# A change to a kernel

A Trainium2 kernel in raw Bass. Each change is traced through the code before it is run; then its result is given, and at the end why.

## The inputs

From the reference program:

~~~python
kernel_name = 'mk_seq_postln_d1_jaxref_r8_72d564'
_drawn_inputs = setup_inputs
def setup_inputs(seed: int=0):
    np.random.seed(seed)
    _w = jnp.asarray
    def _L0_attn_setup():
        import jax, jax.numpy as jnp
        import numpy as np
        EMBED_DIM = 256
        NUM_HEADS = 16
        HEAD_DIM = EMBED_DIM // NUM_HEADS
        BASE = 10000.0
        def rotate_half(x):
            half = x.shape[-1] // 2
            x1, x2 = (x[..., :half], x[..., half:])
            return jnp.concatenate([-x2, x1], axis=-1)
        def apply_rope(x, base=BASE):
            S, Dh = (x.shape[-2], x.shape[-1])
            inv_freq = 1.0 / base ** (jnp.arange(0, Dh, 2, dtype=jnp.float32) / Dh)
            t = jnp.arange(S, dtype=jnp.float32)
            freqs = jnp.einsum('i,j->ij', t, inv_freq)
            emb = jnp.concatenate([freqs, freqs], axis=-1)
            return x * jnp.cos(emb) + rotate_half(x) * jnp.sin(emb)
        key = jax.random.key(seed)
        ks = jax.random.split(key, 9)
        B, S, D = (2, 256, EMBED_DIM)
        xavier = lambda k, shape: jax.random.uniform(k, shape, jnp.float32, -1.0, 1.0) * float(np.sqrt(6.0 / (shape[0] + shape[1])))
        return {'x': jax.random.normal(ks[0], (B, S, D), jnp.float32), 'q_w': xavier(ks[1], (D, D)), 'k_w': xavier(ks[2], (D, D)), 'v_w': xavier(ks[3], (D, D)), 'q_b': jnp.zeros((D,), jnp.float32), 'k_b': jnp.zeros((D,), jnp.float32), 'v_b': jnp.zeros((D,), jnp.float32), 'out_w': xavier(ks[4], (D, D)), 'out_b': jnp.zeros((D,), jnp.float32)}
    _L0_attn_in = _L0_attn_setup()
    def _L0_ffn_setup():
        import jax, jax.numpy as jnp
        import numpy as np
        B, S, H, E, I, TOPK = (1, 128, 256, 16, 128, 2)
        SCALE = 1.0
        key = jax.random.key(seed)
        k0, k1, k2, k3 = jax.random.split(key, 4)
        hidden_states = jax.random.normal(k0, (B, S, H), dtype=jnp.float32)
        gate_w = jax.random.normal(k1, (E, H), dtype=jnp.float32) * 0.02
        gate_up_proj = jax.random.normal(k2, (E, H, 2 * I), dtype=jnp.float32) / np.sqrt(H)
        down_proj = jax.random.normal(k3, (E, I, H), dtype=jnp.float32) / np.sqrt(I)
        return {'hidden_states': hidden_states, 'gate_w': gate_w, 'gate_up_proj': gate_up_proj, 'down_proj': down_proj}
    _L0_ffn_in = _L0_ffn_setup()
    _d = {'L0_attn_x': _L0_attn_in['x'], 'L0_attn_q_w': _L0_attn_in['q_w'], 'L0_attn_k_w': _L0_attn_in['k_w'], 'L0_attn_v_w': _L0_attn_in['v_w'], 'L0_attn_q_b': _L0_attn_in['q_b'], 'L0_attn_k_b': _L0_attn_in['k_b'], 'L0_attn_v_b': _L0_attn_in['v_b'], 'L0_attn_out_w': _L0_attn_in['out_w'], 'L0_attn_out_b': _L0_attn_in['out_b'], 'L0_ffn_gate_w': _L0_ffn_in['gate_w'], 'L0_ffn_gate_up_proj': _L0_ffn_in['gate_up_proj'], 'L0_ffn_down_proj': _L0_ffn_in['down_proj']}
    _x0 = _d['L0_attn_x']
    _d['L0_attn_x'] = jax.random.normal(jax.random.fold_in(jax.random.key(seed), 1), (16, 256, 256), dtype=_x0.dtype)
    del _x0
    return _d
def setup_inputs(seed=0):
    import zlib
    import numpy as np
    out = dict(_drawn_inputs(seed))
    spreads = {'L0_attn_q_b': (0.0, 0.1),
     'L0_attn_k_b': (0.0, 0.1),
     'L0_attn_v_b': (0.0, 0.1),
     'L0_attn_out_b': (0.0, 0.1)}
    factors = {}
    for name, (base, spread) in spreads.items():
        noise = np.random.default_rng([zlib.crc32(name.encode()), seed]).standard_normal(out[name].shape)
        drawn = base * np.exp(spread * noise) if base else spread * noise
        out[name] = jnp.asarray(drawn.astype(out[name].dtype))
    for name, factor in factors.items():
        out[name] = (out[name] * factor).astype(out[name].dtype)
    return out
~~~

## The kernel

This version passes the check below. Parts that the changes do not touch are left out, as marked.

~~~python
from contextlib import ExitStack
import concourse.bass as bass
import numpy as np
from concourse import mybir
ALU = mybir.AluOpType
ACT = mybir.ActivationFunctionType
AX = mybir.AxisListType
F32 = mybir.dt.float32
BF16 = mybir.dt.bfloat16
F16 = mybir.dt.float16
I32 = mybir.dt.int32
U32 = mybir.dt.uint32
P = 128
B, S, D = 16, 256, 256
H, DH = 16, 16
E, I, TOPK = 16, 128, 2
TOK = B * S
TILES = TOK // P
KC = D // P
ST = S // P
EPS = 1e-5
SCALE = float(DH) ** -0.5
NBLK = (TOK * TOPK + E * (P - 1)) // P
NBLK += NBLK % 2
CAP = TOK + P
DEAD = NBLK - TOK * TOPK // P
SLOTS = E * CAP + DEAD * P
ROW = D + 2
GT = 4
GROUPS = TILES // GT
WARM_UP = 8
QROWS = 6 * DH
SROWS = QROWS + 2
CONST = {}
# ... lines 35 to 39 left out
NCONST = _at
UNITS = [
# ... lines 42 to 48 left out
    (7, "pv2", 3),
]
NAMES = [u[1] for u in UNITS]
LAG = {u[1]: u[2] for u in UNITS}
BANK = {name: n % 2 for n, name in enumerate(NAMES)}
MAXLAG = 6
ITERATIONS = B + MAXLAG
ROUTE_STEPS = 6
TABLE_STEPS, TURN_STEPS, WEIGHT_STEPS = 13, 14, 19
LOADS = [(0, GT // 2), (GT // 2, GT)] + [(t, t + GT) for t in range(GT, TILES, GT)]
def runs(i, lag):
    return 0 <= i - lag < B
def build(nc, x, xT, wqkT, wvT, woT, gateT, bqk, bv, bo, gup, down, const, pads, out):
    x_t = x.rearrange("(t p) d -> p t d", p=P)
    out_t = out.rearrange("(t p) d -> p t d", p=P)
    xT_c = xT.rearrange("(c p) t -> p c t", p=P)
    xs_dram = nc.dram_tensor("xs_dram", (SLOTS, ROW), F32).ap()
    ys_dram = nc.dram_tensor("ys_dram", (TOK * TOPK + (E + DEAD) * P, D), F32).ap()
    ys_t = ys_dram[0:TOK * TOPK].rearrange("(t p k) d -> p t (k d)", p=P, k=TOPK)
    with ExitStack() as ctx:
        def sb(name, shape, dt=F32):
            return ctx.enter_context(nc.sbuf_tensor(name, shape, dt))
        def sem(name):
            return ctx.enter_context(nc.semaphore(name))
        cst = sb("cst", [P, NCONST])
        def c(name):
            a, b = CONST[name]
            return cst[:, a:b]
        before16 = sb("before16", [P, P], F16)
        ones16 = sb("ones16", [P, P], F16)
        half_neg = sb("half_neg", [P, GT])
# ... lines 80 to 91 left out
        planes = sb("planes", [P, 2, 4, 3, S], BF16)
        stacks = sb("stacks", [P, 3, 2, H, S], BF16)
        V = sb("V", [P, 2, ST, H, 32])
# ... lines 95 to 110 left out
        x1 = sb("x1", [P, TILES, ROW])
# ... lines 112 to 123 left out
        w_sum = sb("w_sum", [P, 2, TILES])
        wgu = sb("wgu", [P, KC, E, 2 * I])
        late = stacks[:].rearrange("p a b h t -> p (a b h t)").bitcast(F32)
        wgu_flat = wgu[:].rearrange("p c e f -> p c (e f)")
        wdn_flat = late[:, E * D:2 * E * D]
        wdn = wdn_flat.rearrange("p (e h) -> p e h", e=E)
        answers = [flat.rearrange("p (g a n) -> p g a n", g=GROUPS // 2, a=GT)
                   for flat in (wgu[:].rearrange("p c e f -> p (c e f)"), late[:, 0:2 * E * D])]
        probs_f = probs[:].rearrange("p a b s -> p (a b s)")
        o = probs_f[:, 0:2 * GT * D].rearrange("p (u a h) -> p u a h", u=2, a=GT)
        planes_f = planes[:].rearrange("p u c l t -> p (u c l t)").bitcast(F32)
        z = planes_f[:, 0:2 * GT * D].rearrange("p (u a h) -> p u a h", u=2, a=GT)
        yb = planes_f[:, 2 * GT * D:2 * GT * D + 4 * D].rearrange("p (a h) -> p a h", a=4)
        V_f = V[:].rearrange("p u t h j -> p (u t h j)")
        xgT = V_f[:, 0:2 * D].rearrange("p (u c t) -> p u c t", u=2, c=KC)
        sg = V_f[:, 2 * D:2 * D + 2 * I].rearrange("p (u i) -> p u i", u=2)
        inter = V_f[:, 2 * D + 2 * I:2 * D + 4 * I].rearrange("p (u i) -> p u i", u=2)
        interT = V_f[:, 2 * D + 4 * I:2 * D + 6 * I].rearrange("p (u t) -> p u t", u=2)
        diag_homes = (late[:, 2 * E * D:3 * E * D], rope_a[:].rearrange("p c t -> p (c t)"),
                      rope_b[:].rearrange("p c t -> p (c t)"), outT[:].rearrange("p u g t -> p (u g t)"))
        diags = [home[:, n * P:(n + 1) * P] for home in diag_homes for n in range(home.shape[1] // P)]
        xg = probs_f[:, 0:8 * ROW].rearrange("p (a h) -> p a h", a=8)
        count_f = sb("count_f", [P, E])
        blocks_i = sb("blocks_i", [P, 2, E], I32)
        blocks_f = sb("blocks_f", [P, 4, E])
        below = attn[:].rearrange("p t d -> p (t d)")[:, 0:E * E].rearrange("p (e f) -> p e f", e=E)
        tab_f = sb("tab_f", [P, 5])
        tab_i = sb("tab_i", [1, 2, P], I32)
        pad_i = sb("pad_i", [1, E], I32)
        turn16 = sb("turn16", [P, P], F16)
        expert_of = xb[:, 0, 0:P]
        answer_i = sb("answer_i", [P, 4], I32)
        y_f = y[:].rearrange("p t d -> p (t d)")
        z_stats = y_f[:, 0:2 * GT * 6].rearrange("p (u a n) -> p u a n", u=2, a=GT)
        z_moments = y_f[:, 2 * GT * 6:2 * GT * 8].rearrange("p (u a n) -> p u a n", u=2, a=GT)
        z_var, z_shift, z_rs = (y_f[:, 2 * GT * n:2 * GT * (n + 1)].rearrange("p (u a) -> p u a", u=2) for n in (8, 9, 10))
        ps_score = ctx.enter_context(nc.psum_tensor("ps_score", [P, 2, 4, S], F32))
        ps_max = ctx.enter_context(nc.psum_tensor("ps_max", [P, 2, ST, S], F32))
        ps_unit = ctx.enter_context(nc.psum_tensor("ps_unit", [P, 2, 512], F32))
        sums = ([ps_score[:, a, 2 * n, :] for a in range(2) for n in range(2)] + [ps_max[:, a, 0, :] for a in range(2)]
                + [ps_unit[:, a, 0:D] for a in range(2)])
        s_const, s_wqk, s_w, s_experts = (sem("const_loaded"), sem("qk_weights_loaded"), sem("weights_loaded"),
                                          sem("experts_loaded"))
        s_setup, s_setup_pool = sem("setup_vector"), sem("setup_pool")
        s_xqk = [sem(f"xT_qk_loaded{u}") for u in range(2)]
        s_xv = [sem(f"xT_v_loaded{u}") for u in range(2)]
        s_xn = sem("xn_loaded")
        s_stack = [sem(f"stack_loaded{u}") for u in range(3)]
        s_mrows = [sem(f"max_rows_loaded{g}") for g in range(2)]
        filled = {n: sem(f"filled_{n}") for n in NAMES}
# ... lines 174 to 189 left out
        s_of, s_answer = sem("experts_spread"), sem("answer_rows_known")
        s_pad, s_padded, s_be = sem("pad_rows_known"), sem("pad_rows_written"), sem("block_table_ready")
        s_weight = sem("top_weights_step")
        s_xg = [sem(f"rows_loaded{u}") for u in range(8)]
        s_xt, s_xte = sem("block_xT_filled"), sem("block_xT_emptied")
        s_gu, s_sg, s_in = sem("gate_up_filled"), sem("gate_silu_done"), sem("inter_done")
        s_it, s_ite = sem("interT_filled"), sem("interT_emptied")
        s_y, s_ye = sem("block_y_filled"), sem("block_y_emptied")
        s_ys = [sem(f"block_y_written{u}") for u in range(4)]
        s_yt = [sem(f"answers_loaded{n}") for n in range(len(LOADS))]
        s_warm = sem("silu_table_loaded")
        s_diag, s_sum, s_z = sem("weight_diagonals"), sem("answers_summed"), sem("z_with_x1")
        s_zs, s_zm, s_zv, s_zr, s_zf, s_o = (sem("z_stats"), sem("z_moments"), sem("z_var_eps"), sem("z_rstd"),
                                             sem("z_shift"), sem("out_done"))
        s_out = [sem(f"out_written{u}") for u in range(2)]
        def unit(name, dt=F32):
            bank = ps_unit[:, BANK[name], :]
            return bank if dt == F32 else bank.bitcast(dt)
        def wait_bank(pe, i, name):
            n = NAMES.index(name)
            for back in range(1, len(UNITS) * (MAXLAG + 2)):
                m = n - back
                turn = i + (m // len(UNITS))
                other = NAMES[m % len(UNITS)]
# ... lines 214 to 219 left out
                            pe.wait_ge(emptied[other], b + 1)
                    return
        def is_filled(engine, b, name):
            engine.wait_ge(filled[name], b + 1)
        def was_emptied(engine, b, name):
            engine.wait_ge(emptied[name], b + 1)
        N_W_DMA = 5
        STACK_DMAS = 24
        WGU_AT = (0, 0, 4, 5)
        STACK_AT = (0, 3 * DH, 5 * DH)
        ROPE = 5
        HALF = DH // 2
        X = AX.X
        block = ctx.enter_context(nc.Block())
        @block.sync
        def _(sp):
            sp.dma_start(xT_qk[:, 0], xT_c[:, :, 0:S]).then_inc(s_xqk[0], 16)
            sp.dma_start(wqk[:], wqkT.rearrange("(c p) n -> p c n", p=P)).then_inc(s_wqk, 16)
            sp.dma_start(bqk_sb[:], bqk).then_inc(s_wqk, 16)
            sp.dma_start(cst[:], const).then_inc(s_const, 16)
            for dst, src in ((wv[:], wvT.rearrange("(c p) n -> p c n", p=P)),
                             (wo[:], woT.rearrange("(c p) n -> p c n", p=P)),
                             (gw[:], gateT.rearrange("(c p) n -> p c n", p=P)), (bv_cols, bv.rearrange("(c p) n -> p c n", p=P)), (bo_sb[:], bo)):
                sp.dma_start(dst, src).then_inc(s_w, 16)
            def stack_plane(b, j, l):
                sp.wait_ge(s_high[j], b + 1)
                if l:
                    sp.wait_ge(s_rope[j], ROPE * b + 3 + l)
                for half in range(2):
                    for n in range(3 - l):
                        at = (STACK_AT[l] + n * DH if j else STACK_AT[n] + l * DH) + half * HALF
                        sp.dma_start(stacks[at:at + HALF, b % 3, j], planes[:, b % 2, 2 * j + half, l, :]
                                     ).then_inc(s_stack[b % 3], 16)
            for i in range(ITERATIONS):
                u = i % 2
                if runs(i + 1, 0):
                    if i >= 1:
                        sp.wait_ge(filled["qk1"], i)
                    sp.dma_start(xT_qk[:, 1 - u], xT_c[:, :, (i + 1) * S:(i + 2) * S]).then_inc(s_xqk[1 - u], 16)
                if runs(i, 1):
                    if i >= 3:
# ... lines 261 to 286 left out
            for e in range(0, E, 2):
                at = sp.value_load(pad_i[0:1, e:e + 1], min_val=0, max_val=E * CAP)
                sp.dma_start(xs_dram[bass.ds(at, P), :], pads[e * P:(e + 1) * P, :]).then_inc(s_padded, 16)
            def load(b):
                u8 = b % 8
                at = sp.value_load(tab_i[0:1, 1, b:b + 1], min_val=0, max_val=SLOTS - P)
                if b >= 8:
                    sp.wait_ge(s_xt, b - 7)
                    sp.wait_ge(s_answer, b - 7)
                sp.dma_start(xg[:, u8, :], xs_dram[bass.ds(at, P), :]).then_inc(s_xg[u8], 16)
            sp.wait_ge(s_be, 1)
            sp.wait_ge(s_padded, 16 * (E + 1))
            sp.wait_ge(s_scat, 16 * TOPK * TILES)
            for b in range(NBLK):
                load(b)
            sp.wait_ge(s_y, NBLK)
            for u in range(4):
                sp.wait_ge(s_ys[u], 16 * NBLK // 4)
            for n, (a, b) in enumerate(LOADS):
                g = a // GT
                sp.dma_start(answers[g % 2][:, g // 2, a - GT * g:b - GT * g], ys_t[:, a:b, :]).then_inc(s_yt[n], 16)
            for g in range(GROUPS - 1):
                sp.wait_ge(s_o, GT * g + GT)
                sp.dma_start(out_t[:, GT * g:GT * g + GT, :], o[:, g % 2]).then_inc(s_out[g % 2], 16)
            for n in range(0, GT, 2):
                t = TILES - GT + n
                sp.wait_ge(s_o, t + 2)
                sp.dma_start(out_t[:, t:t + 2, :], o[:, 1, n:n + 2]).then_inc(s_out[1], 16)
            sp.wait_ge(s_out[0], 16 * GROUPS // 2)
            sp.wait_ge(s_out[1], 16 * (GROUPS // 2 - 1 + GT // 2))
        @block.gpsimd
        def _(pool):
            pool.memset(half_neg[:], -0.5).then_inc(s_setup_pool, 1)
            pool.memset(V[:], 0.0).then_inc(s_setup_pool, 1)
            pool.wait_ge(s_setup_pool, 2)
            pool.memset(V[:, :, :, :, DH:DH + 1], 1.0).then_inc(s_setup_pool, 1)
            pool.wait_ge(s_const, 16)
            pool.tensor_copy(x1[:, :, D], c("answer")).then_inc(s_setup_pool, 1)
            pool.tensor_copy(running16[:, 0], c("first")).then_inc(s_running, 1)
            def running_sums(b):
                pool.wait_ge(s_chosen, b + 1)
                for t in range(ST):
                    n = ST * b + t
                    pool.wait_ge(s_running, n + 1)
                    pool.tensor_tensor(running16[:, n + 1], running16[:, n], chosen16[:, b % 2, t],
                                       ALU.add).then_inc(s_running, 1)
            def place_rows(b, t):
                pool.wait_ge(s_slot, b + 1)
                pool.wait_ge(s_first, b + 1)
                for k in range(TOPK):
                    pool.indirect_dma_start(out=xs_dram,
                                            out_offset=bass.IndirectOffsetOnAxis(ap=slot_i[:, ST * b + t, k:k + 1], axis=0),
                                            in_=x1[:, ST * b + t, :], in_offset=None).then_inc(s_scat, 16)
            def turn(b, j):
                two = slice(2 * j, 2 * j + 2)
                pool.wait_ge(s_swap[j], 2 * b + 2)
                pool.tensor_tensor(rope_b[:, two], rope_b[:, two], c("sin").rearrange("p (c t) -> p c t", c=2),
                                   ALU.mult).then_inc(s_rope[j], 1)
                pool.wait_ge(s_cos[j], 2 * b + 2)
                pool.wait_ge(s_rope[j], ROPE * b + 1)
                pool.tensor_tensor(rope_a[:, two], rope_a[:, two], rope_b[:, two], ALU.add).then_inc(s_rope[j], 1)
            def split(b, j):
                two = slice(2 * j, 2 * j + 2)
                pool.wait_ge(s_high[j], b + 1)
                pool.tensor_tensor(rope_b[:, two], rope_a[:, two], planes[:, b % 2, two, 0], ALU.subtract).then_inc(s_rope[j], 1)
                pool.wait_ge(s_rope[j], ROPE * b + 3)
                pool.tensor_scalar(planes[:, b % 2, two, 1], rope_b[:, two], 1.0, 0.0, ALU.mult, ALU.add).then_inc(s_rope[j], 1)
                pool.wait_ge(s_rope[j], ROPE * b + 4)
                pool.tensor_tensor(planes[:, b % 2, two, 2], rope_b[:, two], planes[:, b % 2, two, 1],
                                   ALU.subtract).then_inc(s_rope[j], 1)
            def residual(b):
                pool.wait_ge(s_xn, 16 * b + 16)
                if b >= 1:
                    pool.wait_ge(emptied["op"], b)
                else:
                    pool.wait_ge(s_bo, 1)
                pool.tensor_tensor(xb[:], xn[:], bo_sb[:].unsqueeze(1).to_broadcast([P, ST, D]),
                                   ALU.add).then_inc(s_xb, 1)
            def scale_and_shift(b):
                pool.wait_ge(s_mom, ST * b + ST)
                pool.tensor_scalar(vareps[:], moments[:, :, 1], 1.0, EPS, ALU.mult, ALU.add).then_inc(s_ve, 1)
                if b >= 1:
                    pool.wait_ge(s_x1, ST * b)
                pool.tensor_scalar(shift[:], moments[:, :, 0], -1.0, 0.0, ALU.mult, ALU.add).then_inc(s_ve, 1)
                pool.wait_ge(s_ve, 2 * b + 2)
                pool.tensor_tensor(rstd[:], vareps[:], half_neg[:, 0:ST], ALU.pow).then_inc(s_rstd, 1)
                pool.wait_ge(s_rstd, b + 1)
                pool.tensor_tensor(shift[:], shift[:], rstd[:], ALU.mult).then_inc(s_shift, 1)
            for i in range(ITERATIONS):
                if runs(i, 1):
# ... lines 377 to 391 left out
                if runs(i, 0):
                    turn(i, 1)
            for b in range(NBLK):
                u4 = b % 4
                pool.wait_ge(s_answer, b + 1)
                pool.wait_ge(s_ye, b + 1)
                pool.indirect_dma_start(out=ys_dram,
                                        out_offset=bass.IndirectOffsetOnAxis(ap=answer_i[:, u4:u4 + 1], axis=0),
                                        in_=yb[:, u4, :], in_offset=None).then_inc(s_ys[u4], 16)
            for g in range(GROUPS):
                u = g % 2
                pool.wait_ge(s_zm, GT * g + GT)
                if g >= 2:
                    pool.wait_ge(s_o, GT * (g - 1))
                pool.tensor_scalar(z_var[:, u], z_moments[:, u, :, 1], 1.0, EPS, ALU.mult, ALU.add).then_inc(s_zv, 1)
                pool.tensor_scalar(z_shift[:, u], z_moments[:, u, :, 0], -1.0, 0.0, ALU.mult, ALU.add).then_inc(s_zv, 1)
                pool.wait_ge(s_zv, 2 * g + 2)
                pool.tensor_tensor(z_rs[:, u], z_var[:, u], half_neg[:], ALU.pow).then_inc(s_zr, 1)
                pool.wait_ge(s_zr, g + 1)
                pool.tensor_tensor(z_shift[:, u], z_shift[:, u], z_rs[:, u], ALU.mult).then_inc(s_zf, 1)
        @block.scalar
        def _(act):
            def empty(b, name, dst, src):
                is_filled(act, b, name)
                nc.scalar.copy(dst, src).then_inc(emptied[name], 1)
            def exp(b, pair):
                slot = pair % 4
                act.wait_ge(s_score, 8 * b + pair + 1)
                if pair >= 4:
                    act.wait_ge(filled[f"pv{(pair - 4) // 2}"], b + 1)
                elif b >= 1:
                    act.wait_ge(filled[f"pv{(pair + 4) // 2}"], b)
                nc.scalar.activation(probs[:, slot], ps_score[:, pair % 2], ACT.Exp, scale=SCALE).then_inc(s_exp, 1)
            def exchange(b, j):
                act.wait_ge(s_cos[j], 2 * b + 2)
                if b >= 1:
                    act.wait_ge(s_rope[j], ROPE * b)
                for half in range(2):
                    n = 2 * j + half
                    nc.scalar.activation(rope_b[:, 2 * j + 1 - half, :], unit(f"qk{j}")[:, half * S:half * S + S],
                                         ACT.Identity, bias=bqk_sb[:, n:n + 1]).then_inc(s_swap[j], 1)
            def high_plane(b, j):
                act.wait_ge(s_rope[j], ROPE * b + 2)
                if b >= 2:
                    act.wait_ge(s_stack[(b - 2) % 3], 16 * STACK_DMAS * ((b - 2) // 3 + 1))
                two = slice(2 * j, 2 * j + 2)
                nc.scalar.copy(planes[:, b % 2, two, 0], rope_a[:, two]).then_inc(s_high[j], 1)
            def maxima_twice(b, g):
                act.wait_ge(s_red, 16 * b + 8 * g + 8)
                nc.scalar.copy(max_twice[:, :, g].rearrange("p t (l h) -> p t l h", l=2),
                               negmax[:, :, g].unsqueeze(2).to_broadcast([P, ST, 2, 8])).then_inc(s_twice, 1)
            def maxima_high(b, g):
                is_filled(act, b, f"mt{g}")
                nc.scalar.copy(max_hi[:, g, :], unit(f"mt{g}")[0:16, 0:S]).then_inc(s_mhi, 1)
            def maxima_rows(b, g):
                was_emptied(act, b, f"mt{g}")
                act.dma_start(stacks[QROWS:SROWS, b % 3, 0, 8 * g:8 * g + 8, :], mT[:, g, :]).then_inc(s_mrows[g], 16)
            def v_out(b):
                if b >= 2:
                    act.wait_ge(filled["pv3"], b - 1)
                empty(b, "vv", V[:, b % 2, :, :, 0:DH], unit("vv").rearrange("p (t h d) -> p t h d", t=ST, h=H))
            def pv_out(b, g):
                if b >= 2:
                    act.wait_ge(filled["tr1"], b - 1)
                empty(b, f"pv{g}", outT[:, b % 2, g, :], unit(f"pv{g}")[:, 0:S])
            def turned_out(b, name, dst):
                empty(b, name, dst, unit(name).rearrange("p (c t) -> p c t", c=KC))
            def normalise(b):
                act.wait_ge(s_shift, b + 1)
                for t in range(ST):
                    nc.scalar.activation(x1[:, ST * b + t, 0:D], y[:, t, :], ACT.Identity, scale=rstd[:, t:t + 1],
                                         bias=shift[:, t:t + 1]).then_inc(s_x1, 1)
            def exp_of_logits(b):
                is_filled(act, b, "lg")
                if b >= 1:
                    act.wait_ge(s_route, ROUTE_STEPS * (b - 1) + 1)
                nc.scalar.activation(sig[:], unit("lg")[:, 0:ST * E].rearrange("p (t e) -> p t e", t=ST),
                                     ACT.Exp, scale=-1.0).then_inc(emptied["lg"], 1)
            def first_expert(b):
                act.wait_ge(s_route, ROUTE_STEPS * b + 5)
                nc.scalar.copy(x1[:, ST * b:ST * b + ST, D + 1], best_i[:, :, 0]).then_inc(s_first, 1)
            for i in range(ITERATIONS):
                for step in range(8):
# ... lines 475 to 514 left out
                    elif step == 7:
# ... lines 516 to 521 left out
                        if runs(i, 5):
                            first_expert(i - 5)
            nc.scalar.activation(sg[:, 0, 0:1], half_neg[:, 0:1], ACT.Silu).then_inc(s_warm, 1)
            act.wait_ge(s_warm, 1)
            act.wait_ge(s_pad, 1)
            for e in range(1, E, 2):
                at = act.value_load(pad_i[0:1, e:e + 1], min_val=0, max_val=E * CAP)
                act.dma_start(xs_dram[bass.ds(at, P), :], pads[e * P:(e + 1) * P, :]).then_inc(s_padded, 16)
            def xT_out(b, u):
                act.wait_ge(s_xt, b + 1)
                if b >= 2:
                    act.wait_ge(s_gu, b - 1)
                nc.scalar.copy(xgT[:, u].rearrange("p c t -> p (c t)"), ps_score[:, 0, 2 * u, :]).then_inc(s_xte, 1)
            def silu(b, u):
                act.wait_ge(s_gu, b + 1)
                if b >= 2:
                    act.wait_ge(s_in, b - 1)
                nc.scalar.activation(sg[:, u, :], ps_score[:, 1, 2 * u, 0:P], ACT.Silu).then_inc(s_sg, 1)
            def blk(k):
                if k < NBLK:
                    xT_out(k, k % 2)
                if k >= 1:
                    silu(k - 1, (k - 1) % 2)
            def diagonal(n):
                t, k = n // TOPK, n % TOPK
                nc.scalar.activation(diags[n], c("ident"), ACT.Identity, scale=w_top[:, k, t:t + 1]).then_inc(s_diag, 1)
            act.wait_ge(s_table, WEIGHT_STEPS)
            for k in range(NBLK + 1):
                blk(k)
                if 2 <= k < 2 + TOPK * TILES:
                    diagonal(k - 2)
            for t in range(TILES):
                g, m, u = t // GT, t % GT, t // GT % 2
                act.wait_ge(s_zf, g + 1)
                if m == 0 and g >= 2:
                    act.wait_ge(s_out[u], 8 * (g - u))
                nc.scalar.activation(o[:, u, m, :], z[:, u, m, :] if t % 2 else sums[t % 8], ACT.Identity,
                                     scale=z_rs[:, u, m:m + 1], bias=z_shift[:, u, m:m + 1]).then_inc(s_o, 1)
        @block.vector
        def _(dve):
            V_ = nc.vector
            V_.memset(ones16[:], 1.0).then_inc(s_setup, 1)
            pair = float(np.array([0x3F803F80], np.uint32).view(np.float32)[0])
            k_rows = stacks[QROWS:P, :, 1].rearrange("p a h t -> p a (h t)").bitcast(F32)
            V_.memset(k_rows, pair).then_inc(s_setup, 1)
            dve.wait_ge(s_const, 16)
            V_.tensor_copy(before16[:], c("before")).then_inc(s_setup, 1)
# ... lines 569 to 571 left out
            def reduce_head(b, h):
                dve.wait_ge(s_max, 16 * b + h + 1)
                if b >= 1 and h % 8 == 0:
                    dve.wait_ge(s_twice, 2 * (b - 1) + h // 8 + 1)
                V_.tensor_reduce(negmax[:, :, h // 8, h % 8], ps_max[:, h % 2], X, ALU.max, negate=True).then_inc(s_red, 1)
            def turn_cos(b, j):
                is_filled(dve, b, f"qk{j}")
                if b >= 1:
                    dve.wait_ge(s_rope[j], ROPE * (b - 1) + 3)
                for half in range(2):
                    n = 2 * j + half
                    V_.scalar_tensor_tensor(out=rope_a[:, n, :], in0=unit(f"qk{j}")[:, half * S:half * S + S],
                                            scalar=bqk_sb[:, n:n + 1], in1=c("cos"), op0=ALU.add,
                                            op1=ALU.mult).then_inc(s_cos[j], 1)
            def maxima_split(b, g):
                name = f"mt{g}"
                dve.wait_ge(s_mhi, 2 * b + g + 1)
                if b >= 1:
                    dve.wait_ge(s_mrows[g], 16 * b)
                V_.scalar_tensor_tensor(out=mT[:, g, :], in0=max_hi[:, g, :], scalar=c("lower")[0:16, :],
                                        in1=unit(name)[0:16, 0:S], op0=ALU.mult, op1=ALU.add).then_inc(emptied[name], 1)
            def weigh(b, t):
                name = f"tr{t}"
                is_filled(dve, b, name)
                sums = unit(name).rearrange("p (h j) -> p h j", j=32)
                V_.reciprocal(inv[:, t, :], sums[:, :, DH:DH + 1].rearrange("p h j -> p (h j)")).then_inc(s_inv, 1)
                dve.wait_ge(s_inv, ST * b + t + 1)
                V_.tensor_tensor(attn[:, t].rearrange("p (h d) -> p h d", h=H), sums[:, :, 0:DH],
                                 inv[:, t, :].unsqueeze(2).to_broadcast([P, H, DH]), ALU.mult).then_inc(emptied[name], 1)
            def add_residual(b):
                is_filled(dve, b, "op")
                dve.wait_ge(s_xb, b + 1)
                if b >= 1:
                    dve.wait_ge(s_x1, ST * b)
                V_.tensor_tensor(y[:], unit("op").rearrange("p (t d) -> p t d", t=ST), xb[:],
                                 ALU.add).then_inc(emptied["op"], 1)
            def statistics(b):
                was_emptied(dve, b, "op")
                for t in range(ST):
                    V_.bn_stats(stats[:, t, :], y[:, t, :]).then_inc(s_stats, 1)
                for t in range(ST):
                    dve.wait_ge(s_stats, ST * b + t + 1)
                    V_.bn_aggr(moments[:, t, :], stats[:, t, :]).then_inc(s_mom, 1)
            def slots(b):
                is_filled(dve, b, "ps")
                V_.tensor_tensor(placed[:], unit("ps")[:, 0:ST * E].rearrange("p (t e) -> p t e", t=ST)
                                 .unsqueeze(2).to_broadcast([P, ST, TOPK, E]), picked[:], ALU.mult).then_inc(emptied["ps"], 1)
                was_emptied(dve, b, "ps")
                V_.tensor_reduce(slot_i[:, ST * b:ST * b + ST, :], placed[:], X, ALU.max).then_inc(s_slot, 1)
            def order_of_chances(b):
                dve.wait_ge(emptied["lg"], b + 1)
                V_.tensor_scalar(odds[:], sig[:], -1.0, -1.0, ALU.mult, ALU.add).then_inc(s_route, 1)
            def best_chances(b):
                dve.wait_ge(s_route, ROUTE_STEPS * b + 1)
                for t in range(ST):
                    V_.max(best[:, ST * b + t, :], odds[:, t, :]).then_inc(s_route, 1)
            def best_experts(b):
                dve.wait_ge(s_route, ROUTE_STEPS * b + 3)
                if b >= 1:
                    dve.wait_ge(s_first, b)
                for t in range(ST):
                    V_.max_index(best_i[:, t, :], best[:, ST * b + t, :], odds[:, t, :]).then_inc(s_route, 1)
            def pick(b):
                dve.wait_ge(s_route, ROUTE_STEPS * b + 5)
                V_.tensor_tensor(picked[:], c("expert").unsqueeze(1).unsqueeze(1).to_broadcast([P, ST, TOPK, E]),
                                 best_i[:, :, 0:TOPK].unsqueeze(3).to_broadcast([P, ST, TOPK, E]),
                                 ALU.is_equal).then_inc(s_route, 1)
            def choose(b):
                dve.wait_ge(s_route, ROUTE_STEPS * b + 6)
                if b >= 2:
                    dve.wait_ge(filled["ps"], b - 1)
                    dve.wait_ge(s_running, ST * (b - 1) + 1)
                V_.tensor_tensor(chosen16[:, b % 2], picked[:, :, 0], picked[:, :, 1], ALU.add).then_inc(s_chosen, 1)
# ... lines 645 to 686 left out
            def done(ins):
                table_steps[0] += 1
                ins.then_inc(s_table, 1)
                dve.wait_ge(s_table, table_steps[0])
# ... lines 691 to 706 left out
            done(V_.tensor_scalar(turn16[:], c("ident"), tab_f[:, 4:5], None, ALU.mult))
# ... lines 708 to 717 left out
            def gated(b, u):
                dve.wait_ge(s_sg, b + 1)
                if b >= 2:
                    dve.wait_ge(s_it, b - 1)
                V_.tensor_tensor(inter[:, u, :], ps_score[:, 1, 2 * u, I:2 * I], sg[:, u, :], ALU.mult).then_inc(s_in, 1)
            def interT_out(b, u):
                dve.wait_ge(s_it, b + 1)
                if b >= 2:
                    dve.wait_ge(s_y, b - 1)
                V_.tensor_copy(interT[:, u, :], ps_max[:, u, 0, 0:P]).then_inc(s_ite, 1)
            def answer_rows(b):
                u8, u4 = b % 8, b % 4
                dve.wait_ge(s_xg[u8], 2 * (b - u8) + 16)
                if b >= 4:
                    dve.wait_ge(s_ys[u4], 4 * (b - u4))
                V_.scalar_tensor_tensor(out=answer_i[:, u4:u4 + 1], in0=xg[:, u8, D + 1:D + 2],
                                        scalar=expert_of[:, b:b + 1], in1=xg[:, u8, D:D + 1],
                                        op0=ALU.is_equal, op1=ALU.add).then_inc(s_answer, 1)
            def y_out(b):
                u, u4 = b % 2, b % 4
                dve.wait_ge(s_y, b + 1)
                if b >= 4:
                    dve.wait_ge(s_ys[u4], 4 * (b - u4))
                V_.tensor_copy(yb[:, u4, :], ps_unit[:, u, 0:D]).then_inc(s_ye, 1)
            for k in range(NBLK + 3):
                if 0 <= k - 2 < NBLK:
                    interT_out(k - 2, k % 2)
                if 0 <= k - 1 < NBLK:
                    gated(k - 1, (k - 1) % 2)
                if k >= 3:
                    answer_rows(k - 3)
                    y_out(k - 3)
            for t in range(TILES):
                g, m, u = t // GT, t % GT, t // GT % 2
                dve.wait_ge(s_sum, t + 1)
                if t % 2:
                    V_.tensor_tensor(z[:, u, m, :], sums[t % 8], x1[:, t, 0:D], ALU.add).then_inc(s_z, 1)
                    dve.wait_ge(s_z, t // 2 + 1)
                V_.bn_stats(z_stats[:, u, m, :], z[:, u, m, :] if t % 2 else sums[t % 8]).then_inc(s_zs, 1)
                dve.wait_ge(s_zs, t + 1)
                V_.bn_aggr(z_moments[:, u, m, :], z_stats[:, u, m, :]).then_inc(s_zm, 1)
        @block.tensor
        def _(pe):
            T = nc.tensor
            ident = c("ident")
            def scores(b, pair):
                if pair % 4 == 0:
                    pe.wait_ge(s_mrows[pair // 4], 16 * b + 16)
                if 8 * b + pair >= 2:
                    pe.wait_ge(s_exp, 8 * b + pair - 1)
                for n in range(2):
                    head = 2 * pair + n
                    for kt in range(ST):
                        mm = T.matmul(ps_score[:, pair % 2, 2 * n + kt, :],
                                      stacks[0:SROWS, b % 3, 1, head, kt * P:(kt + 1) * P],
                                      stacks[0:SROWS, b % 3, 0, head, :], start=True, stop=True)
                mm.then_inc(s_score, 1)
            def max_scores(b, head):
                if head == 0:
                    pe.wait_ge(s_stack[b % 3], 16 * STACK_DMAS * (b // 3 + 1))
                if 16 * b + head >= 2:
                    pe.wait_ge(s_red, 16 * b + head - 1)
                for qt in range(ST):
                    mm = T.matmul(ps_max[:, head % 2, qt, :],
                                  stacks[0:QROWS, b % 3, 0, head, qt * P:(qt + 1) * P],
                                  stacks[0:QROWS, b % 3, 1, head, :], start=True, stop=True)
                mm.then_inc(s_max, 1)
            def fill(i, name):
                b = i - LAG[name]
# ... lines 787 to 881 left out
            def expert(b):
                return pe.value_load(tab_i[0:1, 0, b:b + 1], min_val=0, max_val=(E - 1) * D)
            for k in range(NBLK + 3):
                if 0 <= k - 1 < NBLK:
                    offset[k - 1] = expert(k - 1)
                if k < NBLK:
# ... lines 888 to 891 left out
                    for n in range(KC):
                        mm = T.transpose(ps_score[:, 0, 2 * u, n * P:(n + 1) * P], xg[:, u8, n * P:(n + 1) * P], ident)
                    mm.then_inc(s_xt, 1)
                if 0 <= k - 1 < NBLK:
                    b, u = k - 1, (k - 1) % 2
# ... lines 897 to 899 left out
                    for n in range(KC):
                        mm = T.matmul(ps_score[:, 1, 2 * u, :], xgT[:, u, n, :], wgu_flat[:, n, bass.ds(offset[b], 2 * I)],
                                      start=(n == 0), stop=(n == KC - 1))
                    mm.then_inc(s_gu, 1)
                if 0 <= k - 2 < NBLK:
                    b, u = k - 2, k % 2
                    pe.wait_ge(s_in, b + 1)
                    if b >= 2:
                        pe.wait_ge(s_ite, b - 1)
                    T.transpose(ps_max[:, u, 0, 0:P], inter[:, u, :], ident).then_inc(s_it, 1)
                if k >= 3:
                    b, u = k - 3, (k - 3) % 2
                    pe.wait_ge(s_ite, b + 1)
                    if b >= 2:
                        pe.wait_ge(s_ye, b - 1)
                    T.matmul(ps_unit[:, u, 0:D], interT[:, u, :], wdn_flat[:, bass.ds(offset.pop(b), D)],
                             start=True, stop=True).then_inc(s_y, 1)
            pe.wait_ge(s_diag, TOPK * TILES)
            pe.wait_ge(s_ye, NBLK)
            for _ in range(2 * WARM_UP):
                T.matmul(ps_max[:, 1, 1], ident, cst[:, 0:S], start=True, stop=True)
            for t in range(TILES):
                g, m, u = t // GT, t % GT, t // GT % 2
                for n, (a, b) in enumerate(LOADS):
                    if t == a:
                        pe.wait_ge(s_yt[n], 16)
                if t >= 8:
                    pe.wait_ge(s_o, t - 7)
                terms = [(diags[TOPK * t + k], answers[u][:, g // 2, m, (1 - k) * D:(2 - k) * D]) for k in range(TOPK)]
                if t % 2 == 0:
                    terms.append((ident, x1[:, t, 0:D]))
                for n, (left, right) in enumerate(terms):
                    mm = T.matmul(sums[t % 8], left, right, start=(n == 0), stop=(n == len(terms) - 1))
                mm.then_inc(s_sum, 1)
def constants():
    a = np.zeros((P, NCONST), np.float32)
    def put(name, v):
        lo, hi = CONST[name]
        a[:, lo:hi] = np.asarray(v, np.float32).reshape(-1, hi - lo)
    p = np.arange(P)
    put("ident", np.eye(P))
    put("before", p[:, None] < p[None, :])
    inv_freq = (np.float32(1.0) / np.float32(10000.0) ** (np.arange(0, DH, 2, dtype=np.float32) / np.float32(DH)))
    angle = (np.arange(S, dtype=np.float32)[:, None] * inv_freq.astype(np.float32)).astype(np.float32)
    cos, sin = np.cos(angle), np.sin(angle)
    cos = np.concatenate([cos, cos], 1)
    sin = np.concatenate([-sin, sin], 1)
    for name, v in (("cos", cos), ("sin", sin)):
        v = np.repeat(v.T, H, axis=0)
        put(name, v[0:P] if name == "cos" else v.reshape(2, P, S).transpose(1, 0, 2).reshape(P, 2 * S))
    e = np.arange(E)
    put("expert", e)
    put("upto", e[None, :] <= e[:, None])
    put("first", e * (CAP // P))
    put("base", e * CAP - (P - 1))
    put("answer", TOPK * (P * np.arange(TILES)[None, :] + p[:, None]))
    put("lower", np.where((p >= 8) & (p < 16), -1, 0))
    put("place", np.stack([p, P * p], 1))
    return a
def pad_rows():
    a = np.zeros(((E + DEAD) * P, ROW), np.float32)
    a[:, D] = TOK * TOPK + np.arange((E + DEAD) * P)
    a[:, D + 1] = E
    return a
def kernel(L0_attn_x, L0_attn_q_w, L0_attn_k_w, L0_attn_v_w, L0_attn_q_b, L0_attn_k_b, L0_attn_v_b,
# ... lines 965 to 967 left out
    def arr(v):
        return np.ascontiguousarray(v)
    def by_dim(w):
        w = np.asarray(w)
        return w.reshape(H, 2, DH // 2, -1).transpose(1, 2, 0, 3).reshape(w.shape)
# ... lines 973 to 990 left out
    args = [nc.dram_tensor(f"in_{name}", a.shape, mybir.dt.from_np(a.dtype), kind="ExternalInput").ap()
            for name, a in arrays.items()]
    out = nc.dram_tensor("out", (TOK, D), F32, kind="ExternalOutput").ap()
# ... lines 994 to 997 left out
~~~

## The check

Each version is built for the chip and then run in the instruction-level simulator with its race detector on. The run must end, and the outputs must be finite and agree with the reference within bounds. A version can fail by a data race, a semaphore race, a deadlock, NaN or inf, wrong values, a read of memory that it has not written, or a refusal by the build. The simulator fills memory that was never written with NaN and refuses most reads of bytes that still belong to an earlier tile.

## Change 1, to the kernel above

~~~diff
--- before.py
+++ after.py
@@ -55,7 +55,10 @@
 ITERATIONS = B + MAXLAG
 ROUTE_STEPS = 6
 TABLE_STEPS, TURN_STEPS, WEIGHT_STEPS = 13, 14, 19
-LOADS = [(0, GT // 2), (GT // 2, GT)] + [(t, t + GT) for t in range(GT, TILES, GT)]
+CHUNKS = ([(0, GT // 2), (GT // 2, GT)] + [(t, t + GT) for t in range(GT, TILES - GT, GT)]
+          + [(TILES - GT, TILES - GT // 2), (TILES - GT // 2, TILES)])
+CHUNK_OF = [n for n, (a, b) in enumerate(CHUNKS) for _ in range(a, b)]
+SUMS = 16
 def runs(i, lag):
     return 0 <= i - lag < B
 def build(nc, x, xT, wqkT, wvT, woT, gateT, bqk, bv, bo, gup, down, const, pads, out):
@@ -130,10 +133,8 @@
         answers = [flat.rearrange("p (g a n) -> p g a n", g=GROUPS // 2, a=GT)
                    for flat in (wgu[:].rearrange("p c e f -> p (c e f)"), late[:, 0:2 * E * D])]
         probs_f = probs[:].rearrange("p a b s -> p (a b s)")
-        o = probs_f[:, 0:2 * GT * D].rearrange("p (u a h) -> p u a h", u=2, a=GT)
         planes_f = planes[:].rearrange("p u c l t -> p (u c l t)").bitcast(F32)
-        z = planes_f[:, 0:2 * GT * D].rearrange("p (u a h) -> p u a h", u=2, a=GT)
-        yb = planes_f[:, 2 * GT * D:2 * GT * D + 4 * D].rearrange("p (a h) -> p a h", a=4)
+        yb = planes_f[:, 0:4 * D].rearrange("p (a h) -> p a h", a=4)
         V_f = V[:].rearrange("p u t h j -> p (u t h j)")
         xgT = V_f[:, 0:2 * D].rearrange("p (u c t) -> p u c t", u=2, c=KC)
         sg = V_f[:, 2 * D:2 * D + 2 * I].rearrange("p (u i) -> p u i", u=2)
@@ -154,14 +155,15 @@
         expert_of = xb[:, 0, 0:P]
         answer_i = sb("answer_i", [P, 4], I32)
         y_f = y[:].rearrange("p t d -> p (t d)")
-        z_stats = y_f[:, 0:2 * GT * 6].rearrange("p (u a n) -> p u a n", u=2, a=GT)
-        z_moments = y_f[:, 2 * GT * 6:2 * GT * 8].rearrange("p (u a n) -> p u a n", u=2, a=GT)
-        z_var, z_shift, z_rs = (y_f[:, 2 * GT * n:2 * GT * (n + 1)].rearrange("p (u a) -> p u a", u=2) for n in (8, 9, 10))
+        z_stats = y_f[:, 0:6 * TILES].rearrange("p (t n) -> p t n", n=6)
+        z_moments = y_f[:, 6 * TILES:8 * TILES].rearrange("p (t n) -> p t n", n=2)
+        z_var, z_shift, z_rs = (y_f[:, n * TILES:(n + 1) * TILES] for n in (8, 9, 10))
         ps_score = ctx.enter_context(nc.psum_tensor("ps_score", [P, 2, 4, S], F32))
         ps_max = ctx.enter_context(nc.psum_tensor("ps_max", [P, 2, ST, S], F32))
         ps_unit = ctx.enter_context(nc.psum_tensor("ps_unit", [P, 2, 512], F32))
-        sums = ([ps_score[:, a, 2 * n, :] for a in range(2) for n in range(2)] + [ps_max[:, a, 0, :] for a in range(2)]
-                + [ps_unit[:, a, 0:D] for a in range(2)])
+        banks = ([ps_score[:, a, n:n + 2, :].rearrange("p t d -> p (t d)") for a in range(2) for n in (0, 2)]
+                 + [ps_max[:, a].rearrange("p t d -> p (t d)") for a in range(2)] + [ps_unit[:, a] for a in range(2)])
+        sums = [banks[n // 2][:, n % 2 * D:(n % 2 + 1) * D] for n in range(SUMS)]
         s_const, s_wqk, s_w, s_experts = (sem("const_loaded"), sem("qk_weights_loaded"), sem("weights_loaded"),
                                           sem("experts_loaded"))
         s_setup, s_setup_pool = sem("setup_vector"), sem("setup_pool")
@@ -196,12 +198,12 @@
         s_it, s_ite = sem("interT_filled"), sem("interT_emptied")
         s_y, s_ye = sem("block_y_filled"), sem("block_y_emptied")
         s_ys = [sem(f"block_y_written{u}") for u in range(4)]
-        s_yt = [sem(f"answers_loaded{n}") for n in range(len(LOADS))]
+        s_yt = [sem(f"answers_loaded{n}") for n in range(len(CHUNKS))]
         s_warm = sem("silu_table_loaded")
-        s_diag, s_sum, s_z = sem("weight_diagonals"), sem("answers_summed"), sem("z_with_x1")
+        s_diag, s_sum = sem("weight_diagonals"), sem("answers_summed")
         s_zs, s_zm, s_zv, s_zr, s_zf, s_o = (sem("z_stats"), sem("z_moments"), sem("z_var_eps"), sem("z_rstd"),
                                              sem("z_shift"), sem("out_done"))
-        s_out = [sem(f"out_written{u}") for u in range(2)]
+        s_out = sem("out_written")
         def unit(name, dt=F32):
             bank = ps_unit[:, BANK[name], :]
             return bank if dt == F32 else bank.bitcast(dt)
@@ -226,7 +228,8 @@
         N_W_DMA = 5
         STACK_DMAS = 24
         WGU_AT = (0, 0, 4, 5)
-        STACK_AT = (0, 3 * DH, 5 * DH)
+        PAIRS = 6
+        PAIR_AT = (0, 3, 5)
         ROPE = 5
         HALF = DH // 2
         X = AX.X
@@ -247,8 +250,8 @@
                     sp.wait_ge(s_rope[j], ROPE * b + 3 + l)
                 for half in range(2):
                     for n in range(3 - l):
-                        at = (STACK_AT[l] + n * DH if j else STACK_AT[n] + l * DH) + half * HALF
-                        sp.dma_start(stacks[at:at + HALF, b % 3, j], planes[:, b % 2, 2 * j + half, l, :]
+                        at = half * PAIRS + (PAIR_AT[l] + n if j else PAIR_AT[n] + l)
+                        sp.dma_start(stacks[at:QROWS:2 * PAIRS, b % 3, j], planes[:, b % 2, 2 * j + half, l, :]
                                      ).then_inc(s_stack[b % 3], 16)
             for i in range(ITERATIONS):
                 u = i % 2
@@ -302,18 +305,13 @@
             sp.wait_ge(s_y, NBLK)
             for u in range(4):
                 sp.wait_ge(s_ys[u], 16 * NBLK // 4)
-            for n, (a, b) in enumerate(LOADS):
+            for n, (a, b) in enumerate(CHUNKS):
                 g = a // GT
                 sp.dma_start(answers[g % 2][:, g // 2, a - GT * g:b - GT * g], ys_t[:, a:b, :]).then_inc(s_yt[n], 16)
-            for g in range(GROUPS - 1):
-                sp.wait_ge(s_o, GT * g + GT)
-                sp.dma_start(out_t[:, GT * g:GT * g + GT, :], o[:, g % 2]).then_inc(s_out[g % 2], 16)
-            for n in range(0, GT, 2):
-                t = TILES - GT + n
-                sp.wait_ge(s_o, t + 2)
-                sp.dma_start(out_t[:, t:t + 2, :], o[:, 1, n:n + 2]).then_inc(s_out[1], 16)
-            sp.wait_ge(s_out[0], 16 * GROUPS // 2)
-            sp.wait_ge(s_out[1], 16 * (GROUPS // 2 - 1 + GT // 2))
+            for a, b in CHUNKS:
+                sp.wait_ge(s_o, b)
+                sp.dma_start(out_t[:, a:b, :], x1[:, a:b, 0:D]).then_inc(s_out, 16)
+            sp.wait_ge(s_out, 16 * len(CHUNKS))
         @block.gpsimd
         def _(pool):
             pool.memset(half_neg[:], -0.5).then_inc(s_setup_pool, 1)
@@ -398,17 +396,14 @@
                 pool.indirect_dma_start(out=ys_dram,
                                         out_offset=bass.IndirectOffsetOnAxis(ap=answer_i[:, u4:u4 + 1], axis=0),
                                         in_=yb[:, u4, :], in_offset=None).then_inc(s_ys[u4], 16)
-            for g in range(GROUPS):
-                u = g % 2
-                pool.wait_ge(s_zm, GT * g + GT)
-                if g >= 2:
-                    pool.wait_ge(s_o, GT * (g - 1))
-                pool.tensor_scalar(z_var[:, u], z_moments[:, u, :, 1], 1.0, EPS, ALU.mult, ALU.add).then_inc(s_zv, 1)
-                pool.tensor_scalar(z_shift[:, u], z_moments[:, u, :, 0], -1.0, 0.0, ALU.mult, ALU.add).then_inc(s_zv, 1)
-                pool.wait_ge(s_zv, 2 * g + 2)
-                pool.tensor_tensor(z_rs[:, u], z_var[:, u], half_neg[:], ALU.pow).then_inc(s_zr, 1)
-                pool.wait_ge(s_zr, g + 1)
-                pool.tensor_tensor(z_shift[:, u], z_shift[:, u], z_rs[:, u], ALU.mult).then_inc(s_zf, 1)
+            for n, (a, b) in enumerate(CHUNKS):
+                pool.wait_ge(s_zm, b)
+                pool.tensor_scalar(z_var[:, a:b], z_moments[:, a:b, 1], 1.0, EPS, ALU.mult, ALU.add).then_inc(s_zv, 1)
+                pool.tensor_scalar(z_shift[:, a:b], z_moments[:, a:b, 0], -1.0, 0.0, ALU.mult, ALU.add).then_inc(s_zv, 1)
+                pool.wait_ge(s_zv, 2 * n + 2)
+                pool.tensor_tensor(z_rs[:, a:b], z_var[:, a:b], half_neg[:, 0:b - a], ALU.pow).then_inc(s_zr, 1)
+                pool.wait_ge(s_zr, n + 1)
+                pool.tensor_tensor(z_shift[:, a:b], z_shift[:, a:b], z_rs[:, a:b], ALU.mult).then_inc(s_zf, 1)
         @block.scalar
         def _(act):
             def empty(b, name, dst, src):
@@ -551,12 +546,9 @@
                 if 2 <= k < 2 + TOPK * TILES:
                     diagonal(k - 2)
             for t in range(TILES):
-                g, m, u = t // GT, t % GT, t // GT % 2
-                act.wait_ge(s_zf, g + 1)
-                if m == 0 and g >= 2:
-                    act.wait_ge(s_out[u], 8 * (g - u))
-                nc.scalar.activation(o[:, u, m, :], z[:, u, m, :] if t % 2 else sums[t % 8], ACT.Identity,
-                                     scale=z_rs[:, u, m:m + 1], bias=z_shift[:, u, m:m + 1]).then_inc(s_o, 1)
+                act.wait_ge(s_zf, CHUNK_OF[t] + 1)
+                nc.scalar.activation(x1[:, t, 0:D], sums[t % SUMS], ACT.Identity, scale=z_rs[:, t:t + 1],
+                                     bias=z_shift[:, t:t + 1]).then_inc(s_o, 1)
         @block.vector
         def _(dve):
             V_ = nc.vector
@@ -747,15 +739,13 @@
                 if k >= 3:
                     answer_rows(k - 3)
                     y_out(k - 3)
-            for t in range(TILES):
-                g, m, u = t // GT, t % GT, t // GT % 2
-                dve.wait_ge(s_sum, t + 1)
-                if t % 2:
-                    V_.tensor_tensor(z[:, u, m, :], sums[t % 8], x1[:, t, 0:D], ALU.add).then_inc(s_z, 1)
-                    dve.wait_ge(s_z, t // 2 + 1)
-                V_.bn_stats(z_stats[:, u, m, :], z[:, u, m, :] if t % 2 else sums[t % 8]).then_inc(s_zs, 1)
-                dve.wait_ge(s_zs, t + 1)
-                V_.bn_aggr(z_moments[:, u, m, :], z_stats[:, u, m, :]).then_inc(s_zm, 1)
+            for t in range(TILES + 1):
+                if t < TILES:
+                    dve.wait_ge(s_sum, t // 2 * 2 + 2)
+                    V_.bn_stats(z_stats[:, t, :], sums[t % SUMS]).then_inc(s_zs, 1)
+                if t >= 1:
+                    dve.wait_ge(s_zs, t)
+                    V_.bn_aggr(z_moments[:, t - 1, :], z_stats[:, t - 1, :]).then_inc(s_zm, 1)
         @block.tensor
         def _(pe):
             T = nc.tensor
@@ -914,23 +904,28 @@
                         pe.wait_ge(s_ye, b - 1)
                     T.matmul(ps_unit[:, u, 0:D], interT[:, u, :], wdn_flat[:, bass.ds(offset.pop(b), D)],
                              start=True, stop=True).then_inc(s_y, 1)
+            def x1_into_sum(t):
+                if t >= SUMS:
+                    pe.wait_ge(s_o, (t - SUMS) // 2 * 2 + 2)
+                T.matmul(sums[t % SUMS], ident, x1[:, t, 0:D], start=True, stop=False)
+            def answers_into_sum(t):
+                g, m = t // GT, t % GT
+                if t in first_of_chunk:
+                    pe.wait_ge(s_yt[CHUNK_OF[t]], 16)
+                for k in range(TOPK):
+                    mm = T.matmul(sums[t % SUMS], diags[TOPK * t + k], answers[g % 2][:, g // 2, m, (1 - k) * D:(2 - k) * D],
+                                  start=False, stop=(k == TOPK - 1))
+                mm.then_inc(s_sum, 1)
+            first_of_chunk = [a for a, b in CHUNKS]
+            pe.wait_ge(s_ye, NBLK)
+            early = range(0, SUMS, 2)
+            for t in early:
+                x1_into_sum(t)
             pe.wait_ge(s_diag, TOPK * TILES)
-            pe.wait_ge(s_ye, NBLK)
-            for _ in range(2 * WARM_UP):
-                T.matmul(ps_max[:, 1, 1], ident, cst[:, 0:S], start=True, stop=True)
             for t in range(TILES):
-                g, m, u = t // GT, t % GT, t // GT % 2
-                for n, (a, b) in enumerate(LOADS):
-                    if t == a:
-                        pe.wait_ge(s_yt[n], 16)
-                if t >= 8:
-                    pe.wait_ge(s_o, t - 7)
-                terms = [(diags[TOPK * t + k], answers[u][:, g // 2, m, (1 - k) * D:(2 - k) * D]) for k in range(TOPK)]
-                if t % 2 == 0:
-                    terms.append((ident, x1[:, t, 0:D]))
-                for n, (left, right) in enumerate(terms):
-                    mm = T.matmul(sums[t % 8], left, right, start=(n == 0), stop=(n == len(terms) - 1))
-                mm.then_inc(s_sum, 1)
+                if t not in early:
+                    x1_into_sum(t)
+                answers_into_sum(t)
 def constants():
     a = np.zeros((P, NCONST), np.float32)
     def put(name, v):
~~~

### Trace

1. The hunks in order.
 - `LOADS` becomes `CHUNKS`, with new `CHUNK_OF` and `SUMS = 16`.
 - `o` and `z` go, and `yb` moves to the start of `planes_f`.
 - `z_stats`, `z_moments`, `z_var`, `z_shift` and `z_rs` get one column set per tile inside `y_f`.
 - `sums` becomes 16 half banks over all 8 PSUM banks.
 - `s_z` goes, `s_out` becomes one semaphore, and `s_yt` is sized by `CHUNKS`.
 - The stack rows are interleaved with partition step 12.
 - The SP tail loads and stores by chunk, and stores from `x1`.
 - The Pool tail runs per chunk, ACT writes `x1` in place, and DVE pipelines `bn_aggr` one tile late.
 - PE puts `x1` into every sum first, eight of them early, and the warm-up matmuls go.

2. Constants. TILES = 4096/128 = 32 and GT = 4. CHUNKS is (0,2), (2,4), then six chunks (4,8) to (24,28), then (28,30), (30,32): ten chunks. Every boundary is even. `CHUNK_OF` has 32 entries: 0,0,1,1,2,2,2,2, ..., 8,8,9,9. No chunk crosses a group of four, so `answers[g % 2][:, g // 2, a - GT * g:b - GT * g]` stays inside one group; (30,32) gives g = 7 and columns 2:4.

3. Stack rows. For `j` = 1 the index `PAIR_AT[l] + n` gives 0,1,2 / 3,4 / 5 for l = 0, 1, 2. For `j` = 0, `PAIR_AT[n] + l` gives 0,3,5 / 1,4 / 2. Both cover 0..5 once, so with `half * PAIRS` the starts are 0..11. `stacks[at:QROWS:12]` from at = 11 reaches 11,23,...,95: eight rows, and from 0 it is 0..84, also eight. Together 96 distinct rows.
 - Do q and k rows still match? Old row blocks: k at STACK_AT[l]/DH + n, q at STACK_AT[n]/DH + l, which are the same pair numbers 0..5. The same block index now selects the same interleaved rows on both sides, and the matmul sums over all rows, so the order is immaterial.
 - The destination holds 8 x 16 x 256 elements and the source 128 x 256, as many as before. The step of 12 is on dim 0; the Trainium skill's DMA page takes a DMA's partition from dim 0 only and warns about later dims, and the later dims here stay within a row. The compute rule of a one-row step is not touched, since PE reads 0:96 or 0:98 contiguously.
 - DMA count: 2 x 2 x 6 = 24 = `STACK_DMAS`. Rows 96 and 97 are not written by these DMAs.

4. `yb`. `planes` is 2·4·3·256 = 6144 bf16 = 3072 fp32 words; `yb` takes words 0..1023, the `u` = 0 half, last used by sequence 14. Could a stack DMA of 14 still read it? `max_scores` on PE waits for `16 * STACK_DMAS * (b // 3 + 1)` on that slot's semaphore, all 24 DMAs. `y_out(0)` on DVE waits for `s_y`, incremented by a later PE matmul. The old reads are ordered before the new write, and the Pool and ACT writes that fed them are too.

5. Statistics space. `y_f` has 512 words: stats 0..191, moments 192..255, then 256..287, 288..319, 320..351. No overlap. First write: `bn_stats` at t = 0 after `s_sum` >= 2. PE reaches that after `s_diag`, which ACT increments after its last `normalise` read of `y`; ACT is strict FIFO per the Trainium skill. Columns are per tile, so the removed Pool wait `s_o, GT * (g - 1)` protected reuse that no longer exists. Lines 645 to 686 and 691 to 717 are partly unseen, and nothing printed there uses this view.

6. Accumulation bits. The Trainium skill's PSUM page says `first_mm` clears a whole bank's bits in the written quadrants, so two open groups in one bank would lose a partial sum. Is that so here?
 - `early` opens t = 0,2,...,14: half 0 of each of the 8 banks, one per bank.
 - t = 0: its answers add with `start=False`, and the group closes. t = 1: `x1_into_sum(1)` clears bank 0's bits when half 0 is already finished; its own two answers follow directly.
 - t = 2 adds onto bank 1, not yet cleared by t = 3. Through t = 15 the same.
 - t = 16: opened and finished before t = 17 opens.
 No bank ever has two of these groups open. The data of the finished half stay, since only bits are cleared.

7. PSUM collisions, bank by bank.
 - DVE on t = 0 waits `s_sum >= 2`, so PE has left bank 0. For t = 1 also 2; for t = 16, 18.
 - ACT on t waits `s_zf >= CHUNK_OF[t] + 1`; Pool got there by `s_zm >= b`, and b even means DVE has read both halves of the bank.
 - PE on t = 16 and 17 waits `s_o >= 2`: ACT has read both halves of bank 0. t = 30 and 31 wait for 16, covering tiles 14 and 15.
 - The early writes: `s_ye >= NBLK` follows DVE's last `y_out`, hence `gated` and `interT_out`; ACT's last `silu` precedes `gated` through `s_sg`, and its `xT_out` reads precede that on ACT. The diagonals that ACT makes write SBUF only.

8. `x1` in place. PE reads `x1[t]` before `s_sum`, and ACT's write follows via `s_sum`, `s_zm`, `s_zf`. The scatter DMAs read `x1` earlier; SP waits `s_scat, 16 * TOPK * TILES` before any `load`, and DVE's `answer_rows` waits `s_xg`, so that chain too reaches ACT. PE's early reads follow the `s_ye` wait, long after ACT's `normalise`. SP stores `x1[:, a:b, 0:D]` after `s_o >= b`, and nothing writes them again.

9. Deadlock. DVE defers `bn_aggr(t - 1)` until after the wait for tile t. Can that close a cycle? `s_zm >= 2` needs iteration t = 2, hence `s_sum >= 4`, free of `s_o`. Chunk (4,8) needs `s_sum >= 10`. PE at t = 20 wants `s_o >= 6`, given by that chunk. PE at t = 30 wants `s_o >= 16`, needing `bn_aggr(15)` at iteration 16, `s_sum >= 18`, which needs `s_o >= 2`. The last iteration t = 32 has no `s_sum` wait. No cycle forms.

10. Semaphores and operands. `s_zs >= t` counts DVE's own ordered increments. Pool's `s_zv >= 2n + 2` covers both producers, then `s_zr >= n + 1`. `s_out` is awaited only at its full total, 160, so mixed completions cannot satisfy it early. `half_neg[:, 0:b - a]` is at most 4 wide. Pool touches SBUF only; each DVE and ACT read has one PSUM operand; every matmul output is 256 fp32 within one bank. `diags` and `answers` keep their waits, `s_diag` and `s_yt[CHUNK_OF[t]]`, the latter at each chunk's first tile.

11. Weighing. The riskiest access is the half-bank sharing; `dve.wait_ge(s_sum, t // 2 * 2 + 2)`, the even chunks and `(t - SUMS) // 2 * 2 + 2` close it. `fill`, `wait_bank` and `kernel` are partly left out, and nothing printed ties them to the change. Small doubt remains over the strided stack destination. The forecast is a pass.

Verdict before the run: it passes the check (chance of passing: 88 in 100).

### Result

The version passed the check. It also gave the right result on a Trainium2 chip.

## Why change 1 passed

A near version failed with a data race:

~~~text
PsumBankConflict: PSUM bank conflict (core 0): DVE READ(ps_score) and the earlier PE WRITE(ps_score) both use PSUM bank 0, partitions 0-31, and nothing orders them: the earlier instruction is PE instruction #2715 and engine DVE is only synchronized with PE instructions through #2712.
Prior Instruction I-13963 :  PE Matmult out=[dt.float32@ps_score_set+256:[[2048, 128], [1, 256]]] in=[dt.float32@wgu_set+512:[[8192, 128], [1, 256]], dt.float32@stacks_set+8576:[[12288, 128], [1, 128]]] start_tensor_calc=False stop_tensor_calc=True tile_size=(128, 128) tile_position=(0, 0)  update:S[answers_summed]++1
[cut]
~~~

From that version to this one:

~~~diff
--- before.py
+++ after.py
@@ -742,5 +742,5 @@
             for t in range(TILES + 1):
                 if t < TILES:
-                    dve.wait_ge(s_sum, t + 1)
+                    dve.wait_ge(s_sum, t // 2 * 2 + 2)
                     V_.bn_stats(z_stats[:, t, :], sums[t % SUMS]).then_inc(s_zs, 1)
                 if t >= 1:
@@ -907,5 +907,5 @@
             def x1_into_sum(t):
                 if t >= SUMS:
-                    pe.wait_ge(s_o, t - SUMS + 1)
+                    pe.wait_ge(s_o, (t - SUMS) // 2 * 2 + 2)
                 T.matmul(sums[t % SUMS], ident, x1[:, t, 0:D], start=True, stop=False)
             def answers_into_sum(t):
~~~

Each PSUM bank now holds two sums: `banks[n // 2]` puts tiles 0 and 1 in bank 0. The easiest break is one engine on tile 0's half while another works on tile 1's. The rule comes from the PSUM skill page, and the message enforces it: guard by bank and quadrant, not by address.

The near version waited `dve.wait_ge(s_sum, t + 1)`. For tile 0 that is 1, which PE meets before writing tile 1. The message names this pair: PE #2715, writing `ps_score_set+256` and updating `answers_summed`, is tile 1's last matmul; DVE was synchronized only through #2712, three matmuls earlier, so tile 0's last. The read and the write touch different halves, and the bank still conflicts.

`t // 2 * 2 + 2` makes DVE wait for 2 at tiles 0 and 1. The second hunk guards reuse: at t = 16 the old value was 1, so PE could write bank 0 while ACT read tile 1; the new value is 2. That fault alone is not run. ACT stays clear of DVE because every chunk boundary is even, so both tiles of a bank lie in one chunk.

Accumulation also holds: bank 0's second `start=True` comes after tile 0's answers are finished. The version also ran correctly on the chip; the near version there is not run.

The trace in hindsight. The forecast was right. Step 7 decided it: DVE waits for 2 at t = 0 and 1 and for 18 at t = 16, and PE waits for `s_o` >= 2 at t = 16 and 17 and >= 16 at t = 30 and 31; all recount correctly. Step 6 rightly closed the separate question of cleared bits. The doubt that step 11 kept, the stack destination with a partition step of 12, is settled by the simulator and chip runs. Step 5 noted partly unseen DVE lines, and step 11 set `fill`, `wait_bank` and `kernel` aside; neither guessed at them.

To carry over. When a change packs two sums into one PSUM bank and quadrant, check that every read, and every refill of the bank, is ordered against the other engines' accesses to both halves and not only to the tile named. Check separately, where the two sums share a quadrant of that bank, that the second `start=True` comes after the first sum is complete.
